# A change to a kernel

A Trainium2 kernel in raw Bass. Each change is traced through the code before it is run; then its result is given, and at the end why.

## The inputs

The reference program's inputs, by name, type and shape:

~~~text
L0_attn_x: float32 [4, 512, 1024]
L0_attn_w_qkv: float32 [1536, 1024]
L0_attn_b_qkv: float32 [1536]
L0_attn_w_o: float32 [1024, 1024]
L0_attn_b_o: float32 [1024]
L0_ffn_gate_w: float32 [8, 1024]
L0_ffn_base_w: float32 [1024, 1024]
L0_ffn_base_b: float32 [1024]
L0_ffn_lora_A: float32 [8, 16, 1024]
L0_ffn_lora_B: float32 [8, 1024, 16]
~~~

## The kernel

This version passes the check below. Parts that the changes do not touch are left out, as marked.

~~~python
from contextlib import ExitStack
import concourse.bass as bass
from concourse import mybir
F32 = mybir.dt.float32
F32R = mybir.dt.float32r
BF16 = mybir.dt.bfloat16
ALU = mybir.AluOpType
ACT = mybir.ActivationFunctionType
AX_X = mybir.AxisListType.X
P = 128
D = 1024
KC = D // P
BATCH, SEQ = 4, 512
NT = BATCH * SEQ // P
TT = SEQ // P
HEADS, KV, HD = 32, 8, 32
REP = HEADS // KV
# ... lines 18 to 20 left out
NG = BATCH * KV
EXP, RANK = 8, 16
ER = EXP * RANK
AGW = EXP + ER
# ... lines 25 to 28 left out
HALF = 512
MASKED = -1.0e30
STACKS = (0, REP, 1, 2, 3)
ST = 3 * HD
OUT_SPLIT = (KC + 1) * D
PIECE = OUT_SPLIT // NG
# ... lines 35 to 38 left out
def wait(eng, sem, value):
    if not (isinstance(value, int) and value <= 0):
        eng.wait_ge(sem, value)
def wait_apart(eng, sem, value, passed):
    if not (isinstance(value, int) and value <= 0):
        if not isinstance(value, int):
            eng.compute_val(value)
            eng.wait_ge(*passed)
# ... lines 47 to 52 stand in the diff
    with eng.Fori(lo // 2, hi // 2) as i:
        for j in range(2):
            step(2 * i + j, j)
    for n in range(hi, last):
        step(n, n % 2)
def build(nc, x, w_qkv, b_qkv, w_out, b_o, w_ffn, b_ffn, cos_t, sin_t, ident_h, causal_h, before_h, out):
    qkv_scratch = nc.dram_tensor("qkv_scratch", [NT, P, QKV], F32).ap()
    att_scratch = nc.dram_tensor("att_scratch", [NG // KV, KV, P, SEQ], F32).ap()
    with ExitStack() as ctx:
# ... lines 62 to 65 left out
        def sem(name):
            return ctx.enter_context(nc.semaphore(name))
        class Map:
            def __init__(self, at):
                self.at = at
            def __call__(self, name, shape, dtype=F32):
                size = mybir.dt.size(dtype)
                for n in shape[1:]:
                    size *= n
                t = nc.alloc_sbuf_tensor_at(name, shape, dtype, offset=self.at)
                self.at += -(-size // 32) * 32
                assert self.at <= limit, (name, self.at - limit)
                return t
# ... lines 79 to 85 left out
        before = m("before", [P, EXP, EXP])
# ... lines 87 to 91 left out
        ln_nm = [m(f"ln_nm{j}", [P, 1]) for j in range(2)]
        ln_ve = [m(f"ln_ve{j}", [P, 1]) for j in range(2)]
        ln_mm = [m(f"ln_mm{j}", [P, 1]) for j in range(2)]
        minus_half = m("minus_half", [P, 1])
        minus_one = m("minus_one", [P, 1])
        eps_col = m("eps_col", [P, 1])
        common_end = m.at
        phase1_at = common_end
        m = Map(phase1_at)
        wq_h = m("wq_h", [P, KC, QKV], F32R)
        wq_l = m("wq_l", [P, KC, QKV], F32R)
        wq_raw = [m(f"wq_raw{j}", [P, QKV]) for j in range(WQ_RING)]
        wq_end = m.at
        m = Map(phase1_at)
# ... lines 106 to 115 stand in the diff
        att = [m(f"att{j}", [P, SEQ]) for j in range(2)]
        raw_at = m.at
        grp = [m(f"grp{j}", [P, TT, GW]) for j in range(2)]
        stack = [m(f"stack{j}", [P, TT, REP + 1, ST], F32R) for j in range(2)]
        raw_limit = m.at
# ... lines 121 to 131 stand in the diff
        xt_l = [m(f"xt_l{j}", [P, KC, P], F32R) for j in range(2)]
        qkv = [m(f"qkv{j}", [P, KV, GW]) for j in range(2)]
        qkv_end = m.at
        m = Map(phase3_at)
        x1 = [m(f"x1_{j}", [P, D]) for j in range(2)]
# ... lines 137 to 143 stand in the diff
        m = Map(raw_at)
        raw_f = [m(f"raw_f{j}", [P, FW]) for j in range(WF_RING)]
        assert m.at <= raw_limit
        m = Map(raw_at)
        xt2_h = m("xt2_h", [P, KC, P], F32R)
        xt2_l = m("xt2_l", [P, KC, P], F32R)
# ... lines 150 to 156 left out
        for c in range(1, KC - 2):
            wf_l[c] = m(f"wf_l{c}", [P, FW], F32R)
        m = Map(max(m.at, phase2_end, qkv_end))
        tables_at = m.at
        at_in = m("at_in", [P, KC, P])
        at_h = m("at_h", [P, KC, P], F32R)
# ... lines 163 to 172 stand in the diff
        gate_w = m("gate_w", [P, EXP])
        gate_s = m("gate_s", [P, 1])
        gate_r = m("gate_r", [P, 1])
        m = Map(tables_at)
        rope_c = m("rope_c", [P, KV, REP + 1, HD])
        rope_s = m("rope_s", [P, KV, REP + 1, HD])
# ... lines 179 to 181 left out
        bank = [ctx.enter_context(nc.psum_tensor(f"bank{i}", [P, HALF], F32)) for i in range(8)]
        ident_loaded = sem("ident_loaded")
        row_loaded = sem("row_loaded")
        late_loaded = sem("late_loaded")
        const_ready = sem("const_ready")
# ... lines 187 to 194 left out
        xt_ps = sem("xt_ps")
        xt_hi = sem("xt_hi")
        xt_ready = sem("xt_ready")
        proj_ps = sem("proj_ps")
        qkv_step = sem("qkv_step")
# ... lines 200 to 206 left out
        split_lo = sem("split_lo")
# ... lines 208 to 210 left out
        row_max_0 = sem("row_max_0")
        row_max = sem("row_max")
        shift_step = sem("shift_step")
        shift_ps = sem("shift_ps")
        shift_sb = sem("shift_sb")
# ... lines 216 to 220 left out
        pv_ps = sem("pv_ps")
        att_ready = sem("att_ready")
# ... lines 223 to 228 left out
        at_hi = sem("at_hi")
        at_ready = sem("at_ready")
        o_ps = sem("o_ps")
# ... lines 232 to 250 left out
        N_LATE = 3
        FIRST_X = (x_loaded[0], 16)
        @block.sync
        def _(sp):
# ... lines 255 to 260 left out
            def load_x(t, j):
                wait_apart(sp, xn_ready, t - 1, FIRST_X)
                sp.dma_start(x_in[j][:], x[t]).then_inc(x_loaded[j], 16)
            for c in range(WQ_RING, KC):
                if c == KC - 1:
                    load_x(2, 0)
                sp.wait_ge(wq_ready, c - WQ_RING + 1)
                sp.dma_start(wq_raw[c % WQ_RING][:], w_qkv[:, c, :]).then_inc(wq_loaded[c % WQ_RING], 16)
            sp.dma_start(bq_row[:], b_qkv[0].partition_broadcast(P)).then_inc(row_loaded, 16)
            sp.dma_start(cos_sb[:], cos_t).then_inc(row_loaded, 16)
# ... lines 271 to 276 stand in the diff
            def store_qkv(t, j):
# ... lines 278 to 285 stand in the diff
            def load_group(n, j):
                b, g = group(n)
                wait_apart(sp, split_hi, 3 * (n - 1), FIRST_X)
                wait(sp, split_lo, 2 * (n - 1))
                if isinstance(n, int):
                    for i in range(2):
                        sp.wait_ge(qkv_stored[i], 16 * TT // 2 * (b + 1))
                src = qkv_scratch.rearrange("(b t) p (g c) -> b g p t c", t=TT, c=GW)[b, g]
                sp.dma_start(grp[j][:], src).then_inc(grp_loaded[j], 16)
            def load_v(n, j):
                b, g = group(n)
                wait_apart(sp, pv_ps, n - 1, FIRST_X)
# ... lines 298 to 303 left out
            def store_att(n, j):
                b, g = group(n)
                wait_apart(sp, att_ready, n + 1, FIRST_X)
                sp.dma_start(att_scratch[b, g], att[j][:]).then_inc(att_stored[j], 16)
            def io2(n, j):
                if live(n + 3, 2, NG):
                    load_group(n + 3, 1 - j)
                if live(n - 2, 0, NG):
                    store_att(n - 2, j)
                if live(n + 2, 2, NG):
# ... lines 314 to 332 stand in the diff
                    wait(sp, att_stored[i], 16 * KV // 2 * (t // TT + 1))
                src = att_scratch.rearrange("b g p (t c) -> b t p g c", c=P)[t // TT, t % TT]
                sp.dma_start(at_in[:], src).then_inc(att_loaded, 16)
# ... lines 336 to 338 left out
            def load_ffn(c):
                wait(sp, wf_ready, c - WF_RING + 1)
                sp.dma_start(raw_f[c % WF_RING][:], w_ffn[:, c, :]).then_inc(wf_loaded[c % WF_RING], 16)
            def store_out(t, j):
                wait_apart(sp, z_step, 7 * t + 7, FIRST_X)
# ... lines 344 to 349 stand in the diff
                load_ffn(c)
            io2(NG, 0)
# ... lines 352 to 358 stand in the diff
                    load_att(t + 2)
                if live(t - 1, 0, NT):
                    store_out(t - 1, 1 - j)
                if live(t + 2, 0, NT):
                    load_res(t + 2)
            run_steps(sp, 0, 2, NT - 2, NT + 1, io3)
# ... lines 365 to 367 left out
        def _(pool):
            def scale_and_shift(j, count, before_it):
                nc.gpsimd.tensor_tensor(ln_ve[j][:], ln_mv[j][:, 1:2], eps_col[:], ALU.add).then_inc(count, 1)
                nc.gpsimd.tensor_tensor(ln_mm[j][:], ln_mv[j][:, 0:1], minus_one[:], ALU.mult).then_inc(count, 1)
                pool.wait_ge(count, before_it + 1)
                nc.gpsimd.tensor_tensor(ln_rs[j][:], ln_ve[j][:], minus_half[:], ALU.pow).then_inc(count, 1)
                pool.wait_ge(count, before_it + 3)
# ... lines 375 to 391 left out
            def piece_hi(n, j):
                wait_apart(pool, wo_loaded[j], 16 * (n // 2) + 16, (half_set, 3))
                nc.gpsimd.tensor_copy(wo_h[:, bass.ds(n * PIECE, PIECE)], wo_raw[j][:]).then_inc(wo_hi, 1)
            def piece_lo(n, j):
                hi = wo_h[:, bass.ds(n * PIECE, PIECE)]
                lo = wo_l[:, bass.ds(n * PIECE, PIECE)]
                pool.wait_ge(wo_hi, n + 1)
                nc.gpsimd.tensor_tensor(lo, wo_raw[j][:], hi.bitcast(F32), ALU.subtract).then_inc(wo_ready, 1)
            def split_group(n, j):
                pool.wait_ge(split_hi, 3 * n + 3)
                qk = grp[j][:, :, 0:QKW].rearrange("p t (h c) -> p t h c", c=HD)
                hi = stack[j][:, :, :, 0:HD].bitcast(F32)
# ... lines 404 to 407 left out
            def step2(n, j):
                if live(n + 2, 0, NG):
                    split_group(n + 2, j)
                mask(n, j, 0)
                mask(n, j, 1)
                piece_hi(n, j)
                mask(n, j, 2)
                piece_lo(n, j)
                mask(n, j, 3)
# ... lines 417 to 437 left out
        def _(act):
            def normalise1(t, j):
                act.wait_ge(ln1_norm, 4 * t + 4)
                wait(act, xt_ps, t - 1)
                nc.scalar.activation(xn[j][:], x_in[j][:], ACT.Identity, bias=ln_nm[j][:], scale=ln_rs[j][:]
                                     ).then_inc(xn_ready, 1)
            def transposed1(t, j):
                wait(act, proj_ps, 3 * (t - 1))
                act.wait_ge(xt_ps, t + 1)
                for h in range(2):
                    last = nc.scalar.copy(xt_h[j][:, 4 * h:4 * h + 4, :].rearrange("p c t -> p (c t)"), bank[h][:])
                last.then_inc(xt_hi, 1)
            def step1(t, j):
                if live(t + 1, 0, NT):
                    transposed1(t + 1, 1 - j)
                if live(t + 2, 0, NT):
                    normalise1(t + 2, j)
            normalise1(0, 0)
            for c in range(KC):
                act.wait_ge(wq_loaded[c % WQ_RING], 16 * (c // WQ_RING + 1))
                nc.scalar.copy(wq_h[:, c, :], wq_raw[c % WQ_RING][:]).then_inc(wq_hi, 1)
# ... lines 459 to 464 left out
            normalise1(3, 1)
            transposed1(2, 0)
# ... lines 467 to 474 stand in the diff
                nc.scalar.copy(dst, bank[0][0:ST, :]).then_inc(stack_sb, 1)
            def shift_to_stack(n, j, h):
                if h == 0:
                    act.wait_ge(shift_ps, n + 1)
                nc.scalar.copy(q_t[j][ST:P, h, :], bank[0][HD * h:HD * h + HD, :]).then_inc(shift_sb, 1)
            def exps(n, j, h, parts):
                for part in parts:
# ... lines 482 to 488 stand in the diff
                    act.wait_ge(score_ps, UNITS * n + i + 1)
                    nc.scalar.activation(prob[j][:, h, lo:lo + w], bank[4 + i % 2][:, 0:w], ACT.Exp,
                                         scale=INV_SQRT_HD).then_inc(prob_ready, 1)
            def step2(n, j):
                here, after = live(n, 0, NG), live(n + 1, 0, NG)
# ... lines 494 to 519 left out
                first_stack(0)
                exps_of(3, 0, 1, 2)
# ... lines 522 to 527 stand in the diff
                nc.scalar.activation(y[:], y[:], ACT.Identity, bias=ln_nm[0][:], scale=ln_rs[0][:]
                                     ).then_inc(y_norm, 1)
            def normalise_x1(t, j):
                act.wait_ge(y_scale, 8 * t + 8)
                nc.scalar.activation(y[:], x1[j][:], ACT.Identity, bias=ln_nm[0][:], scale=ln_rs[0][:]
                                     ).then_inc(y_norm, 1)
            def transposed2(t):
                act.wait_ge(xt2_ps, t + 1)
                for h in range(2):
                    last = nc.scalar.copy(xt2_h[:, 4 * h:4 * h + 4, :].rearrange("p c t -> p (c t)"), bank[2 + h][:])
                last.then_inc(xt2_hi, 1)
            def gate(t):
                act.wait_ge(gate_step, 12 * t + 2)
                nc.scalar.activation(gate_e[:], logit[:], ACT.Exp, bias=neg_top[:]).then_inc(gate_exp, 1)
            def low_to_sbuf(t):
                act.wait_ge(low_ps, t + 1)
                nc.scalar.copy(low_h[:], bank[7][:, 0:P]).then_inc(low_hi, 1)
            def normalise_z(t, j):
                act.wait_ge(z_scale, 4 * t + 4)
# ... lines 547 to 556 stand in the diff
                if live(t + 1, 0, NT):
                    normalise_y(t + 1)
# ... lines 559 to 572 stand in the diff
        def _(dve):
            def statistics(src, j, count, before_it):
                for h in range(2):
                    nc.vector.bn_stats(ln_st[j][:, h, :], src[:, HALF * h:HALF * h + HALF]).then_inc(count, 1)
                wait_apart(dve, count, before_it + 2, FIRST_X)
                nc.vector.bn_aggr(ln_mv[j][:], ln_st[j][:]).then_inc(count, 1)
            def stats1(t, j):
                dve.wait_ge(x_loaded[j], 16 * (t // 2) + 16)
                wait(dve, xn_ready, t - 1)
                statistics(x_in[j], j, ln1_step, 3 * t)
            def lo1(t, j):
                dve.wait_ge(xt_hi, t + 1)
                for h in range(2):
                    part = slice(4 * h, 4 * h + 4)
                    last = nc.vector.tensor_tensor(
                        xt_l[j][:, part, :].rearrange("p c t -> p (c t)"), bank[h][:],
                        xt_h[j][:, part, :].rearrange("p c t -> p (c t)").bitcast(F32), ALU.subtract)
                last.then_inc(xt_ready, 1)
            def bias(t, j):
                wait(dve, qkv_stored[j], 16 * (t // 2))
                flat = qkv[j][:].rearrange("p g c -> p (g c)")
                for n in range(3):
                    dve.wait_ge(proj_ps, 3 * t + n + 1)
                    cols = slice(HALF * n, HALF * n + HALF)
                    nc.vector.tensor_tensor(flat[:, cols], bank[2 + 3 * j + n][:], bq_row[:, cols], ALU.add
                                            ).then_inc(qkv_step, 1)
            def rope(t, j):
                qk = qkv[j][:, :, 0:QKW].rearrange("p g (h c) -> p g h c", c=HD)
                half = HD // 2
                tt = t % TT
                def table(tab, lo, hi):
                    row = tab[:, bass.ds(tt, 1), lo:hi]
                    return row.unsqueeze(1).broadcast_to([P, KV, REP + 1, hi - lo])
                dve.wait_ge(qkv_step, 7 * t + 3)
                nc.vector.tensor_tensor(rope_c[:], qk, table(cos_sb, 0, HD), ALU.mult).then_inc(qkv_step, 1)
                nc.vector.tensor_tensor(rope_s[:, :, :, 0:half], qk[:, :, :, half:HD], table(sin_sb, 0, half),
                                        ALU.mult).then_inc(qkv_step, 1)
                nc.vector.tensor_tensor(rope_s[:, :, :, half:HD], qk[:, :, :, 0:half], table(sin_sb, half, HD),
                                        ALU.mult).then_inc(qkv_step, 1)
# ... lines 612 to 619 stand in the diff
            stats1(0, 0)
            stats1(1, 1)
            for c in range(KC):
                dve.wait_ge(wq_hi, c + 1)
                nc.vector.tensor_tensor(wq_l[:, c, :], wq_raw[c % WQ_RING][:], wq_h[:, c, :].bitcast(F32),
                                        ALU.subtract).then_inc(wq_ready, 1)
                if c == 0:
                    lo1(0, 0)
                elif c == 2:
                    lo1(1, 1)
                elif c == 6:
                    stats1(2, 0)
            stats1(3, 1)
# ... lines 633 to 638 stand in the diff
            dve.wait_ge(ident_loaded, 16)
            nc.vector.tensor_copy(ident_r[:], ident[:]).then_inc(const_ready, 1)
            nc.vector.tensor_copy(ident_b[:], ident[:]).then_inc(const_ready, 1)
            nc.vector.tensor_copy(causal_b[:], causal[:]).then_inc(const_ready, 1)
# ... lines 643 to 649 stand in the diff
                qk = grp[j][:, :, 0:QKW].rearrange("p t (h c) -> p t h c", c=HD)
                q, k = qk[:, :, 0:REP, :], qk[:, :, REP, :]
                def slot(i):
                    return stack[j][:, :, :, HD * i:HD * i + HD]
                nc.vector.tensor_copy(slot(0), qk).then_inc(split_hi, 1)
                nc.vector.tensor_copy(slot(2)[:, :, 0:REP, :], q).then_inc(split_hi, 1)
                nc.vector.tensor_copy(slot(1)[:, :, REP, :], k).then_inc(split_hi, 1)
            def maxima(n, i):
                h, part = i // 3, i % 3
                if i == 0:
                    wait(dve, shift_step, 2 * n)
                dve.wait_ge(row_ps, UNITS * n + i + 1)
# ... lines 662 to 671 stand in the diff
                nc.vector.tensor_copy(shift[:, :, :, 0], neg_max[:]).then_inc(shift_step, 1)
                dve.wait_ge(shift_step, 2 * n + 1)
                nc.vector.tensor_tensor(shift[:, :, :, 1], neg_max[:], shift[:, :, :, 0].bitcast(F32),
                                        ALU.subtract).then_inc(shift_step, 1)
            def turn_denominators(n):
                dve.wait_ge(den_ps, n + 1)
                nc.vector.transpose(den_t[:], bank[7][:]).then_inc(den_step, 1)
            def invert_denominators(n):
                dve.wait_ge(den_step, 3 * n + 1)
                nc.vector.reciprocal(den_r[:], den_t[:, 0:SEQ:HD]).then_inc(den_step, 1)
            def spread_inverses(n):
                dve.wait_ge(den_step, 3 * n + 2)
                nc.vector.transpose(den_i[:].rearrange("p (b c) -> p b c", c=HD),
                                    den_r[:].unsqueeze(2).broadcast_to([P, SEQ // HD, HD])).then_inc(den_step, 1)
            def quotient(n, j):
                dve.wait_ge(den_step, 3 * n + 3)
                dve.wait_ge(pv_ps, n + 1)
                wait(dve, att_stored[j], 16 * (n // 2))
                nc.vector.tensor_tensor(att[j][:], bank[6][:], den_i[:], ALU.mult).then_inc(att_ready, 1)
            def step2(n, j):
                after, before_it = live(n + 1, 0, NG), live(n - 1, 0, NG)
# ... lines 693 to 707 left out
                if before_it:
                    spread_inverses(n - 1)
                maxima_of(8, 9, 10, 11)
# ... lines 711 to 730 stand in the diff
                for n in range(2):
                    dve.wait_ge(o_ps, 2 * t + n + 1)
                    cols = slice(HALF * n, HALF * n + HALF)
                    nc.vector.tensor_tensor(y[:, cols], bank[n][:], bo_row[:, cols], ALU.add).then_inc(y_step, 1)
                dve.wait_ge(y_step, s + 2)
                statistics(y, 0, y_step, s + 2)
            def residual1(t, j):
                s = 9 * t
                dve.wait_ge(res_loaded, 16 * t + 16)
                dve.wait_ge(y_norm, 2 * t + 1)
                wait(dve, z_step, 7 * (t - 1))
                nc.vector.tensor_tensor(x1[j][:], y[:], x_res[:], ALU.add).then_inc(y_step, 1)
                dve.wait_ge(y_step, s + 6)
                statistics(x1[j], 0, y_step, s + 6)
            def lo2(t):
                dve.wait_ge(xt2_hi, t + 1)
                for h in range(2):
                    part = slice(4 * h, 4 * h + 4)
                    last = nc.vector.tensor_tensor(
                        xt2_l[:, part, :].rearrange("p c t -> p (c t)"), bank[2 + h][:],
                        xt2_h[:, part, :].rearrange("p c t -> p (c t)").bitcast(F32), ALU.subtract)
                last.then_inc(xt2_ready, 1)
            def gate(t):
# ... lines 754 to 781 left out
                wait(dve, low_ps, t)
                step(nc.vector.tensor_tensor(low[:], bank[4][:, EXP:AGW].rearrange("p (e r) -> p e r", r=RANK),
                                             gate_w[:].unsqueeze(2).broadcast_to([P, EXP, RANK]), ALU.mult))
            def low_lo(t):
                dve.wait_ge(low_hi, t + 1)
                nc.vector.tensor_tensor(low_l[:], bank[7][:, 0:P], low_h[:].bitcast(F32), ALU.subtract
                                        ).then_inc(low_ready, 1)
            def ffn_sum(t, j):
                s = 7 * t
                dve.wait_ge(lora_ps, t + 1)
                wait(dve, out_stored[j], 16 * (t // 2))
                for b, (at, w) in enumerate(FFN_COLS):
                    lo = max(at, AGW)
                    cols = slice(lo - AGW, at + w - AGW)
                    nc.vector.tensor_tensor(z[j][:, cols], bank[4 + b][:, lo - at:w], bf_row[:, cols], ALU.add
                                            ).then_inc(z_step, 1)
                dve.wait_ge(z_step, s + 3)
                statistics(z[j], 1, z_step, s + 3)
            def residual2(t, j):
# ... lines 801 to 810 stand in the diff
                if live(t - 1, 0, NT):
                    residual2(t - 1, 1 - j)
                if live(t + 2, 0, NT):
                    split_att(t + 2)
                if live(t + 1, 0, NT):
# ... lines 816 to 831 stand in the diff
            mm = nc.tensor.matmul
            def product(dst, a_h, a_l, w_h, w_l, start, stop):
                mm(dst, a_h, w_h, start=start, stop=False, skip_group_check=True)
                mm(dst, a_l, w_h, start=False, stop=False, skip_group_check=True)
                return mm(dst, a_h, w_l, start=False, stop=stop, skip_group_check=True)
            def transpose1(t, j):
                pe.wait_ge(xn_ready, t + 1)
                wait(pe, xt_ready, t)
                for c in range(KC):
                    last = nc.tensor.transpose(bank[c // 4][:, P * (c % 4):P * (c % 4) + P],
                                               xn[j][:, P * c:P * c + P], ident[:])
                last.then_inc(xt_ps, 1)
            def project_chunk(t, j, n, c):
                cols = slice(HALF * n, HALF * n + HALF)
                return product(bank[2 + 3 * j + n][:], xt_h[j][:, c, :], xt_l[j][:, c, :],
                               wq_h[:, c, cols], wq_l[:, c, cols], c == 0, c == KC - 1)
            def project_part(t, j, c):
                if c == 0:
                    pe.wait_ge(xt_ready, t + 1)
                pe.wait_ge(wq_ready, c + 1)
                for n in range(3):
# ... lines 853 to 869 stand in the diff
            transpose1(1, 1)
            project_part(0, 0, 1)
            for c in range(2, KC):
                project_part(0, 0, c)
                project_part(1, 1, c - 2)
# ... lines 875 to 882 stand in the diff
                    pe.wait_ge(split_lo, 2 * n + 2)
                wait(pe, stack_sb, 5 * n + s)
                if s == 2:
                    wait(pe, shift_sb, 4 * n)
                head = STACKS[s]
                for tt in range(TT):
                    last = nc.tensor.transpose(bank[0][0:ST, P * tt:P * tt + P].bitcast(F32R),
                                               stack[j][:, tt, head, :], ident_r[:])
                last.then_inc(stack_ps, 1)
            def shift_transpose(n):
                pe.wait_ge(shift_step, 2 * n + 2)
                pe.wait_ge(stack_sb, min(5 * n + 7, 5 * NG) if isinstance(n, int) else 5 * n + 7)
                for tt in range(TT):
                    last = nc.tensor.transpose(bank[0][:, P * tt:P * tt + P].bitcast(F32R),
                                               shift[:, tt, :, :].rearrange("p h c -> p (h c)"), ident_r[:])
# ... lines 898 to 904 stand in the diff
                else:
                    wait(pe, row_max_0, UNITS * (before_it + 1) + i - 2)
                for qb, at in (((0, 0), (1, 2 * P)), ((2, 0),), ((3, 0),))[part]:
                    w = max(P * (qb + 1), 2 * P)
                    mm(bank[1 + part][:, at:at + w], q_t[j][0:ST, h, P * qb:P * qb + P], k_t[j][0:ST, 0:w],
                       start=True, stop=False, skip_group_check=True)
                    diag = slice(at + P * qb, at + P * qb + P)
                    last = mm(bank[1 + part][:, diag], ident_b[:], causal_b[:], start=False, stop=True,
                              skip_group_check=True)
# ... lines 914 to 921 stand in the diff
                    last = mm(bank[4 + i % 2][:, at:at + w], k_t[j][:, P * kc:P * kc + P], q_t[j][:, h, q0:SEQ],
                              start=True, stop=True, skip_group_check=True)
                last.then_inc(score_ps, 1)
            def weigh(n, j, kc, values):
                if kc == 0:
                    if values:
                        wait(pe, att_ready, n)
                        pe.wait_ge(v_loaded[j], 16 * (n // 2) + 16)
                    else:
                        pe.wait_ge(prob_masked, 8 * n + 8)
                        wait(pe, den_step, 3 * n - 2)
                at = (0, 512, 896, 1280)[kc]
                w = SEQ - P * kc
                dst = bank[6] if values else bank[7]
                for h in range(REP):
                    last = mm(dst[HD * h:HD * h + HD, P * kc:SEQ], v_sb[j][:, kc, :] if values else ones[:],
# ... lines 938 to 970 stand in the diff
                pe.wait_ge(y_norm, 2 * t + 2)
                wait(pe, xt2_ready, t)
                for c in range(KC):
                    last = nc.tensor.transpose(bank[2 + c // 4][:, P * (c % 4):P * (c % 4) + P],
                                               y[:, P * c:P * c + P], ident[:])
                last.then_inc(xt2_ps, 1)
            def ffn(t):
                pe.wait_ge(xt2_ready, t + 1)
                wait(pe, z_step, 7 * (t - 1) + 3)
                for b, (at, w) in enumerate(FFN_COLS):
                    for c in range(KC):
                        if isinstance(t, int) and t == 0 and b == 0:
                            pe.wait_ge(wf_ready, c + 1)
                        last = product(bank[4 + b][:, 0:w], xt2_h[:, c, :], xt2_l[:, c, :], wf_h[c][:, at:at + w],
                                       wf_l[c][:, at:at + w], c == 0, False)
                    last.then_inc(ffn_ps, 1)
            def transpose_low(t):
                pe.wait_ge(gate_step, 12 * t + 12)
                wait(pe, low_ready, t)
                nc.tensor.transpose(bank[7][:, 0:P], low[:].rearrange("p e r -> p (e r)"), ident[:]).then_inc(low_ps, 1)
            def lora(t):
                pe.wait_ge(low_ready, t + 1)
                for b, (at, w) in enumerate(FFN_COLS):
                    lo = max(at, AGW)
                    cols = slice(KC * D + lo - AGW, KC * D + at + w - AGW)
                    last = product(bank[4 + b][:, lo - at:w], low_h[:], low_l[:], wo_h[:, cols], wo_l[:, cols],
# ... lines 997 to 1004 stand in the diff
                if live(t - 1, 0, NT):
                    lora(t - 1)
                if live(t + 1, 2, NT):
# ... lines 1008 to 1016 stand in the diff
def kernel(L0_attn_x, L0_attn_w_qkv, L0_attn_b_qkv, L0_attn_w_o, L0_attn_b_o, L0_ffn_gate_w, L0_ffn_base_w,
           L0_ffn_base_b, L0_ffn_lora_A, L0_ffn_lora_B):
# ... lines 1019 to 1023 left out
    order = []
# ... lines 1025 to 1029 left out
    order = np.concatenate(order)
# ... lines 1031 to 1062 left out
~~~

## The check

Each version is built for the chip and then run in the instruction-level simulator with its race detector on. The run must end, and the outputs must be finite and agree with the reference within bounds. A version can fail by a data race, a semaphore race, a deadlock, NaN or inf, wrong values, a read of memory that it has not written, or a refusal by the build. The simulator fills memory that was never written with NaN and refuses most reads of bytes that still belong to an earlier tile.

## Change 1, to the kernel above

~~~diff
--- before.py
+++ after.py
@@ -47,6 +47,8 @@
         eng.wait_ge(sem, value)
 def live(n, lo, hi):
     return not isinstance(n, int) or lo <= n < hi
+def only(n, value):
+    return isinstance(n, int) and n == value
 def run_steps(eng, first, lo, hi, last, step):
     for n in range(first, lo):
         step(n, n % 2)
@@ -106,10 +108,7 @@
         wo_h = m("wo_h", [P, OUT_SPLIT], F32R)
         wo_l = m("wo_l", [P, OUT_SPLIT], F32R)
         phase3_at = m.at
-        q_t = [m(f"q_t{j}", [P, REP, SEQ], F32R) for j in range(2)]
-        shift = m("shift", [P, TT, REP, HD], F32R)
-        neg_max = m("neg_max", [P, TT, REP])
-        den_r = m("den_r", [P, SEQ // HD])
+        prob = [m("prob0", [P, REP, 1408])]
         z_at = m.at
         den_t = m("den_t", [P, SEQ])
         den_i = m("den_i", [P, SEQ])
@@ -121,11 +120,15 @@
         v_sb = [m(f"v_sb{j}", [P, TT, HD]) for j in range(2)]
         wo_raw = [m(f"wo_raw{j}", [P, PIECE]) for j in range(2)]
         k_t = [m(f"k_t{j}", [P, SEQ], F32R) for j in range(2)]
-        assert m.at >= wq_end
-        prob_at = m.at
-        prob = [m(f"prob{j}", [P, REP, 1408]) for j in range(2)]
+        den_r = m("den_r", [P, SEQ // HD])
+        m.at = max(m.at, wq_end)
+        x_at = m.at
+        q_t = [m(f"q_t{j}", [P, REP, SEQ], F32R) for j in range(2)]
+        shift = m("shift", [P, TT, REP, HD], F32R)
+        neg_max = m("neg_max", [P, TT, REP])
+        prob.append(m("prob1", [P, REP, 1408]))
         phase2_end = m.at
-        m = Map(prob_at)
+        m = Map(x_at)
         x_in = [m(f"x_in{j}", [P, D]) for j in range(2)]
         xn = [m(f"xn{j}", [P, D]) for j in range(2)]
         xt_h = [m(f"xt_h{j}", [P, KC, P], F32R) for j in range(2)]
@@ -137,7 +140,13 @@
         y = m("y", [P, D])
         wf_h, wf_l = [None] * KC, [None] * KC
         wf_h[0] = m("wf_h0", [P, FW], F32R)
+        at1_l = m("at1_l", [P, KC, P], F32R)
+        low = m("low", [P, EXP, RANK])
+        later = m("later", [P, EXP, EXP])
+        equal = m("equal", [P, EXP, EXP])
         assert m.at <= z_at
+        m = Map(phase3_at + D * 4)
+        at1_h = m("at1_h", [P, KC, P], F32R)
         m = Map(z_at)
         z = [m(f"z{j}", [P, D]) for j in range(2)]
         assert m.at <= raw_at
@@ -163,10 +172,7 @@
         at_l = m("at_l", [P, KC, P], F32R)
         x_res = m("x_res", [P, D])
         wf_l[0] = m("wf_l0", [P, FW], F32R)
-        low = m("low", [P, EXP, RANK])
         logit = m("logit", [P, EXP])
-        later = m("later", [P, EXP, EXP])
-        equal = m("equal", [P, EXP, EXP])
         rank = m("rank", [P, EXP])
         neg_top = m("neg_top", [P, 1])
         gate_e = m("gate_e", [P, EXP])
@@ -271,6 +277,7 @@
             sp.dma_start(sin_sb[:], sin_t).then_inc(row_loaded, 16)
             sp.dma_start(causal[:], causal_h).then_inc(row_loaded, 16)
             load_x(3, 1)
+            load_x(4, 0)
             sp.dma_start(before[:], before_h[0].partition_broadcast(P)).then_inc(late_loaded, 16)
             sp.dma_start(bo_row[:], b_o[0].partition_broadcast(P)).then_inc(late_loaded, 16)
             sp.dma_start(bf_row[:], b_ffn[0].partition_broadcast(P)).then_inc(late_loaded, 16)
@@ -278,8 +285,8 @@
                 wait_apart(sp, qkv_step, 7 * t + 7, FIRST_X)
                 sp.dma_start(qkv_scratch[t], qkv[j][:].rearrange("p g c -> p (g c)")).then_inc(qkv_stored[j], 16)
             def io1(t, j):
-                if live(t + 2, 4, NT):
-                    load_x(t + 2, j)
+                if live(t + 3, 5, NT):
+                    load_x(t + 3, 1 - j)
                 store_qkv(t, j)
             def group(n):
                 return n // KV, n % KV
@@ -314,19 +321,21 @@
                     load_piece(n + 2, j)
                 if live(n + 1, 2, NG):
                     load_v(n + 1, 1 - j)
-            run_steps(sp, 0, 2, NT - 2, NT - 2, io1)
+            run_steps(sp, 0, 2, NT - 4, NT - 4, io1)
             load_piece(0, 0)
             load_piece(1, 1)
             load_group(0, 0)
             load_group(1, 1)
             load_v(0, 0)
             load_v(1, 1)
-            io1(NT - 2, 0)
+            for t in range(NT - 4, NT - 1):
+                io1(t, t % 2)
             io2(-1, 1)
+            io2(0, 0)
             store_qkv(NT - 1, 1)
             for i in range(2):
                 sp.wait_ge(qkv_stored[i], 16 * (NT // 2))
-            run_steps(sp, 0, 2, NG - 4, NG, io2)
+            run_steps(sp, 1, 2, NG - 4, NG, io2)
             def load_att(t):
                 wait_apart(sp, at_ready, t, FIRST_X)
                 for i in range(2):
@@ -344,6 +353,7 @@
                 sp.dma_start(out[t], z[j][:]).then_inc(out_stored[j], 16)
             load_att(0)
             load_res(0)
+            load_att(1)
             sp.wait_ge(stack_ps, 5 * NG)
             sp.wait_ge(split_lo, 2 * NG)
             for c in range(WF_RING):
@@ -352,7 +362,6 @@
             io2(NG + 1, 1)
             for c in range(WF_RING, KC):
                 load_ffn(c)
-            load_att(1)
             load_res(1)
             def io3(t, j):
                 if live(t + 2, 0, NT):
@@ -467,8 +476,11 @@
             run_steps(act, 2, 2, NT - 2, NT, step1)
             def split_att(t):
                 act.wait_ge(att_loaded, 16 * t + 16)
-                wait(act, o_ps, 2 * t)
-                nc.scalar.copy(at_h[:], at_in[:]).then_inc(at_hi, 1)
+                if only(t, 1):
+                    nc.scalar.copy(at1_h[:], at_in[:]).then_inc(at_hi, 1)
+                else:
+                    wait(act, o_ps, 2 * t)
+                    nc.scalar.copy(at_h[:], at_in[:]).then_inc(at_hi, 1)
             def stack_to_sbuf(n, j, s):
                 act.wait_ge(stack_ps, 5 * n + s + 1)
                 dst = k_t[j][0:ST, :] if STACKS[s] == REP else q_t[j][0:ST, STACKS[s], :]
@@ -482,7 +494,7 @@
                     i = 3 * h + part
                     if i == 0:
                         wait(act, pv_ps, n - 1)
-                        if isinstance(n, int) and n == 1:
+                        if only(n, 1):
                             for k in range(2):
                                 act.wait_ge(qkv_stored[k], 16 * (NT // 2))
                     lo, w = ((0, 512), (512, 384), (896, 512))[part]
@@ -522,6 +534,8 @@
                 first_stack(1)
             run_steps(act, -2, 2, NG - 2, NG - 1, step2)
             split_att(0)
+            act.wait_ge(pv_ps, NG - 1)
+            split_att(1)
             step2(NG - 1, 1)
             def normalise_y(t):
                 act.wait_ge(y_scale, 8 * t + 4)
@@ -547,10 +561,13 @@
                 nc.scalar.activation(z[j][:], z[j][:], ACT.Identity, bias=ln_nm[1][:], scale=ln_rs[1][:]
                                      ).then_inc(z_norm, 1)
             def step3(t, j):
+                if only(t, NT - 1):
+                    low_to_sbuf(t - 1)
                 if live(t, 0, NT):
                     transposed2(t)
                 if live(t - 1, 0, NT):
-                    low_to_sbuf(t - 1)
+                    if not only(t, NT - 1):
+                        low_to_sbuf(t - 1)
                     normalise_z(t - 1, 1 - j)
                 if live(t + 2, 0, NT):
                     split_att(t + 2)
@@ -559,14 +576,14 @@
                     normalise_x1(t + 1, 1 - j)
                 if live(t, 0, NT):
                     gate(t)
+            normalise_y(0)
             act.wait_ge(pv_ps, NG)
             act.wait_ge(wo_ready, NG)
             for c in range(KC):
                 act.wait_ge(wf_loaded[c % WF_RING], 16 * (c // WF_RING + 1))
                 nc.scalar.copy(wf_h[c][:], raw_f[c % WF_RING][:]).then_inc(wf_hi, 1)
-            split_att(1)
-            normalise_y(0)
-            normalise_x1(0, 0)
+                if c == 1:
+                    normalise_x1(0, 0)
             act.wait_ge(wf_ready, KC)
             run_steps(act, 0, 2, NT - 2, NT + 1, step3)
         @block.vector
@@ -612,8 +629,9 @@
                 dve.wait_ge(qkv_step, 7 * t + 6)
                 nc.vector.tensor_tensor(qk, rope_c[:], rope_s[:], ALU.add).then_inc(qkv_step, 1)
             def step1(t, j):
-                lo1(t + 1, 1 - j)
-                if live(t + 2, 0, NT):
+                if live(t + 1, 4, NT):
+                    lo1(t + 1, 1 - j)
+                if live(t + 2, 5, NT):
                     stats1(t + 2, j)
                 bias(t, j)
                 rope(t, j)
@@ -633,6 +651,8 @@
             lo1(2, 0)
             dve.wait_ge(row_loaded, 16 * N_ROWS)
             bias(0, 0)
+            lo1(3, 1)
+            stats1(4, 0)
             rope(0, 0)
             bias(1, 1)
             rope(1, 1)
@@ -643,7 +663,7 @@
             nc.vector.memset(ones[:], 1.0).then_inc(const_ready, 1)
             for j in range(2):
                 nc.vector.memset(k_t[j][ST:P, :].bitcast(F32), 1.0).then_inc(const_ready, 1)
-            run_steps(dve, 2, 2, NT - 2, NT - 2, step1)
+            run_steps(dve, 2, 4, NT - 2, NT - 2, step1)
             def split(n, j):
                 dve.wait_ge(grp_loaded[j], 16 * (n // 2) + 16)
                 wait(dve, stack_ps, 5 * (n - 1))
@@ -662,10 +682,10 @@
                 for qb, at in (((0, 0), (1, 2 * P)), ((2, 0),), ((3, 0),))[part]:
                     last = nc.vector.tensor_reduce(neg_max[:, qb, h:h + 1], bank[1 + part][:, at:at + P * (qb + 1)],
                                                    AX_X, ALU.max, negate=True)
-                last.then_inc(row_max_0 if isinstance(n, int) and n == 0 else row_max, 1)
+                last.then_inc(row_max_0 if only(n, 0) else row_max, 1)
             def split_maxima(n):
                 wait(dve, shift_ps, n)
-                if isinstance(n, int) and n == 0:
+                if only(n, 0):
                     dve.wait_ge(row_max_0, UNITS)
                 else:
                     dve.wait_ge(row_max, UNITS * (n - 1) + UNITS)
@@ -711,20 +731,23 @@
                 if after:
                     split_maxima(n + 1)
             split(0, 0)
-            step1(NT - 2, 0)
-            split(1, 1)
-            bias(NT - 1, 1)
+            lo1(NT - 1, 1)
+            bias(NT - 2, 0)
             nc.vector.memset(shift[:].bitcast(F32), 0.0).then_inc(const_ready, 1)
             dve.wait_ge(const_ready, 7)
+            rope(NT - 2, 0)
+            split(1, 1)
             step2(-1, 1)
+            bias(NT - 1, 1)
+            step2(0, 0)
             rope(NT - 1, 1)
-            run_steps(dve, 0, 4, NG - 2, NG, step2)
+            run_steps(dve, 1, 4, NG - 2, NG, step2)
             def split_att(t):
                 dve.wait_ge(at_hi, t + 1)
-                nc.vector.tensor_tensor(at_l[:], at_in[:], at_h[:].bitcast(F32), ALU.subtract).then_inc(at_ready, 1)
+                hi, lo = (at1_h, at1_l) if only(t, 1) else (at_h, at_l)
+                nc.vector.tensor_tensor(lo[:], at_in[:], hi[:].bitcast(F32), ALU.subtract).then_inc(at_ready, 1)
             split_att(0)
-            step2(NG, 0)
-            step2(NG + 1, 1)
+            split_att(1)
             def project_sum(t):
                 s = 9 * t
                 wait(dve, xt2_ps, t)
@@ -801,10 +824,13 @@
                 dve.wait_ge(z_norm, t + 1)
                 nc.vector.tensor_tensor(z[j][:], z[j][:], x1[j][:], ALU.add).then_inc(z_step, 1)
             def step3(t, j):
+                if only(t, NT - 1):
+                    low_lo(t - 1)
                 if live(t, 0, NT):
                     lo2(t)
                 if live(t - 1, 0, NT):
-                    low_lo(t - 1)
+                    if not only(t, NT - 1):
+                        low_lo(t - 1)
                     ffn_sum(t - 1, 1 - j)
                 if live(t + 1, 0, NT):
                     project_sum(t + 1)
@@ -816,16 +842,17 @@
                     residual1(t + 1, 1 - j)
                 if live(t, 0, NT):
                     gate(t)
+            dve.wait_ge(late_loaded, 16 * N_LATE)
+            project_sum(0)
+            residual1(0, 0)
+            step2(NG, 0)
+            step2(NG + 1, 1)
             for c in range(KC):
                 dve.wait_ge(wf_hi, c + 1)
                 nc.vector.tensor_tensor(wf_l[c][:], raw_f[c % WF_RING][:], wf_h[c][:].bitcast(F32), ALU.subtract
                                         ).then_inc(wf_ready, 1)
-            dve.wait_ge(late_loaded, 16 * N_LATE)
             for j in range(2):
                 dve.wait_ge(att_stored[j], 16 * (NG // 2))
-            project_sum(0)
-            split_att(1)
-            residual1(0, 0)
             run_steps(dve, 0, 4, NT - 2, NT + 1, step3)
         @block.tensor
         def _(pe):
@@ -853,17 +880,17 @@
                     last = project_chunk(t, j, n, c)
                     if c == KC - 1:
                         last.then_inc(proj_ps, 1)
-            def project(t, j):
-                pe.wait_ge(xt_ready, t + 1)
+            def project_bank(t, j, n):
+                if n == 0:
+                    pe.wait_ge(xt_ready, t + 1)
+                pe.wait_ge(qkv_step, 7 * (t - 2) + n + 1)
+                for c in range(KC):
+                    last = project_chunk(t, j, n, c)
+                last.then_inc(proj_ps, 1)
+            def step1(t, j):
+                transpose1(t + 1, 1 - j)
                 for n in range(3):
-                    pe.wait_ge(qkv_step, 7 * (t - 2) + n + 1)
-                    for c in range(KC):
-                        last = project_chunk(t, j, n, c)
-                    last.then_inc(proj_ps, 1)
-            def step1(t, j):
-                if live(t + 1, 0, NT):
-                    transpose1(t + 1, 1 - j)
-                project(t, j)
+                    project_bank(t, j, n)
             pe.wait_ge(ident_loaded, 16)
             transpose1(0, 0)
             project_part(0, 0, 0)
@@ -875,8 +902,7 @@
             transpose1(2, 0)
             for c in range(KC - 2, KC):
                 project_part(1, 1, c)
-            run_steps(pe, 2, 2, NT - 2, NT, step1)
-            pe.wait_ge(const_ready, 6)
+            run_steps(pe, 2, 2, NT - 2, NT - 1, step1)
             def stack_transpose(n, j, s):
                 if s == 0:
                     pe.wait_ge(split_hi, 3 * n + 3)
@@ -898,7 +924,7 @@
                 last.then_inc(shift_ps, 1)
             def row_scores(before_it, j, i):
                 h, part = i // 3, i % 3
-                if part == 0:
+                if isinstance(before_it, int) and (before_it < 0 or part == 0 and before_it == NG - 2):
                     pe.wait_ge(stack_sb, 5 * before_it + 7 + h)
                 if not isinstance(before_it, int) or UNITS * before_it + i - 2 > 0:
                     pe.wait_ge(row_max, UNITS * before_it + i - 2)
@@ -914,8 +940,10 @@
                 last.then_inc(row_ps, 1)
             def scores(n, j, i):
                 h, part = i // 3, i % 3
-                if part == 0:
+                if part == 0 and (h == 0 or only(n, NG - 1)):
                     pe.wait_ge(shift_sb, 4 * n + h + 1)
+                if only(n, 0) and i == 1:
+                    pe.wait_ge(qkv_step, 7 * (NT - 1) + 3)
                 wait(pe, prob_ready, UNITS * n + i - 1)
                 for kc, at, q0 in (((0, 0, 0),), ((1, 0, P),), ((2, 0, 2 * P), (3, 2 * P, 2 * P)))[part]:
                     w = SEQ - q0
@@ -938,33 +966,52 @@
                               prob[j][:, h, at:at + w], start=(kc == 0), stop=(kc == TT - 1), skip_group_check=True)
                 if kc == TT - 1:
                     last.then_inc(pv_ps if values else den_ps, 1)
-            order = ("T0 D0 C0 R0 C1 D1 R1 C2 R2 S2 C3 D2 R3 C4 S3 R4 C5 D3 R5 C6 R6 S4 V0 C7 R7 C8 N0 R8 C9 "
+            order = ("T0 D0 C0 R0 C1 D1 R1 C2 R2 S2 C3 D2 S3 R3 C4 R4 C5 D3 R5 S4 C6 R6 V0 C7 R7 C8 N0 R8 C9 "
                      "R9 C10 R10 C11 N1 R11 V1 V2 V3").split()
+            def unit(what, n, j):
+                kind, i = what[0], int(what[1:])
+                if kind == "S" and live(n + 1, 0, NG):
+                    stack_transpose(n + 1, 1 - j, i)
+                if kind == "N" and live(n + 2, 0, NG):
+                    stack_transpose(n + 2, j, i)
+                if kind == "R" and live(n + 1, 0, NG):
+                    row_scores(n, 1 - j, i)
+                if kind == "T" and live(n, 0, NG):
+                    shift_transpose(n)
+                if kind == "C" and live(n, 0, NG):
+                    scores(n, j, i)
+                if kind in "DV" and live(n - 1, 0, NG):
+                    weigh(n - 1, 1 - j, i, kind == "V")
             def step2(n, j):
-                before_it, here, after = live(n - 1, 0, NG), live(n, 0, NG), live(n + 1, 0, NG)
                 for what in order:
-                    kind, i = what[0], int(what[1:])
-                    if kind == "S" and after:
-                        stack_transpose(n + 1, 1 - j, i)
-                    if kind == "N" and live(n + 2, 0, NG):
-                        stack_transpose(n + 2, j, i)
-                    if kind == "R" and after:
-                        row_scores(n, 1 - j, i)
-                    if kind == "T" and here:
-                        shift_transpose(n)
-                    if kind == "C" and here:
-                        scores(n, j, i)
-                    if kind in "DV" and before_it:
-                        weigh(n - 1, 1 - j, i, kind == "V")
+                    unit(what, n, j)
+            pe.wait_ge(const_ready, 6)
+            step2(-2, 0)
+            project_bank(NT - 1, 1, 0)
             pe.wait_ge(qkv_step, 7 * (NT - 2) + 3)
-            run_steps(pe, -2, 2, NG - 2, NG + 1, step2)
+            last_tile = [(n, c) for n in range(1, 3) for c in range(KC)]
+            for what in order:
+                if what[0] in "RSN":
+                    unit(what, -1, 1)
+                if what[0] == "R":
+                    for n, c in last_tile[:2 if what == "R0" else 1]:
+                        last = project_chunk(NT - 1, 1, n, c)
+                        if c == KC - 1:
+                            last.then_inc(proj_ps, 1)
+                    del last_tile[:2 if what == "R0" else 1]
+            for n, c in last_tile:
+                last = project_chunk(NT - 1, 1, n, c)
+                if c == KC - 1:
+                    last.then_inc(proj_ps, 1)
+            run_steps(pe, 0, 2, NG - 2, NG, step2)
             def project_out(t, n):
                 if n == 0:
                     pe.wait_ge(at_ready, t + 1)
                 wait(pe, y_step, 9 * (t - 1) + n + 1)
                 for c in range(KC):
                     cols = slice(D * c + HALF * n, D * c + HALF * n + HALF)
-                    last = product(bank[n][:], at_h[:, c, :], at_l[:, c, :], wo_h[:, cols], wo_l[:, cols],
+                    hi, lo = (at1_h, at1_l) if only(t, 1) else (at_h, at_l)
+                    last = product(bank[n][:], hi[:, c, :], lo[:, c, :], wo_h[:, cols], wo_l[:, cols],
                                    c == 0, c == KC - 1)
                 last.then_inc(o_ps, 1)
             def transpose2(t):
@@ -997,8 +1044,10 @@
                                    False, True)
                 last.then_inc(lora_ps, 1)
             def step3(t, j):
+                if only(t, NT - 1):
+                    transpose_low(t - 1)
                 transpose2(t)
-                if live(t - 1, 0, NT):
+                if not only(t, NT - 1) and live(t - 1, 0, NT):
                     transpose_low(t - 1)
                 if live(t + 1, 2, NT):
                     project_out(t + 1, 0)
@@ -1008,9 +1057,13 @@
                     project_out(t + 1, 1)
                 ffn(t)
             pe.wait_ge(wo_ready, NG)
-            for t in range(2):
-                for n in range(2):
-                    project_out(t, n)
+            pe.wait_ge(shift_sb, 4 * NG)
+            for n in range(2):
+                project_out(0, n)
+            step2(NG, 0)
+            for n in range(2):
+                project_out(1, n)
+            pe.wait_ge(att_ready, NG)
             run_steps(pe, 0, 2, NT - 2, NT, step3)
             transpose_low(NT - 1)
             lora(NT - 1)
~~~

### Trace

1. Hunks in order.
- `only` helper added.
- Map: `prob[0]` replaces `q_t/shift/neg_max/den_r` at `phase3_at`. `den_r` follows `k_t`. `q_t`, `shift`, `neg_max`, `prob1` go to `x_at`, which phase 1's `x_in`, `xn`, `xt_h`, `xt_l`, `qkv` share.
- `at1_h`, `at1_l` added; `low`, `later`, `equal` move into the area before `z_at`.
- SP: `load_x` one tile earlier; `io1`/`io2` reordered at the phase border; `load_att(1)` earlier.
- ACT: `split_att(1)` uses `at1_h`, after `pv_ps >= NG-1`; `normalise_y(0)` earlier; `low_to_sbuf` order in the last tile.
- DVE: `lo1(3)`, `stats1(4)` earlier; border reordered (`split`, `lo1`, `bias`, `rope`, `step2`); phase 3 start reordered.
- PE: `project_bank`; `step2(-2)` ahead of tile 15's projection; that projection interleaved with step -1; waits thinned in `row_scores` and `scores`; order string; step NG between the first two output projections; last-tile `transpose_low`.

2. Overlay at `x_at`, bytes from it. `q_t` 0–16384, `shift` 16384–18432, `neg_max` to 18496, `prob1` to 41024. Phase 1: `x_in` 0–8192, `xn` 8192–16384, `xt_h0` 16384–20480, `xt_h1` to 24576, `xt_l` to 32768, `qkv0` to 38912, `qkv1` to 45056. Does the `shift` memset hit `xt_h0` while tile 14 is projected? DVE runs `bias(NT - 2, 0)` first, which waits `proj_ps` up to 45, all three banks of tile 14. `neg_max` is written later still. `prob1` is covered by `only(n, 1)` with `qkv_stored` 128 on both semaphores. `q_t0` over `x_in` and `q_t1` over `xn` are written by ACT after `transposed1(15)` waited `xt_ps >= 16`.

3. `prob0` sits at 73728–96256 above `phase1_at`, inside `wq_l` (49152–98304). The first exp waits `score_ps >= 1`, and C0 is issued after all of tile 15's matmuls; the Trainium skill states that MATMULs complete in program order. No conflict remains there.

4. `x_in` prefetch: `load_x(4, 0)` waits `xn_ready >= 3`, so tile 2 has left `x_in[0]`. In the loop, t=5: `load_x(8, 0)` waits 7, tile 6 done. Last: t=12 loads 15 after `xn_ready >= 14`. Sound.

5. DVE start: `lo1(3,1)` waits `xt_hi >= 4`. ACT's `transposed1(3)` waits `proj_ps >= 6`, PE's `transpose1(3)` waits `xt_ready >= 3` given by `lo1(2,0)`; neither needs `rope(0)`. `stats1(4)` waits `xn_ready >= 3`. Then `step1(2)` skips both early items and `step1(3)` does `lo1(4)` and `stats1(5)`; counters stay in sequence. No cycle.

6. Thinned waits. `row_scores` for group n+1, head h, needs `stack_sb >= 5(n+1)+2+h`. R0: T0 waits `5n+7`. R3: S3 now precedes it and waits 5(n+1)+3. R6: S4 precedes, waits 5(n+1)+4. R9: N0 precedes, waits 5(n+2). For n = NG-2, where N0 is absent, the explicit wait remains. `scores` for h >= 1: S2 precedes C3 and waits `shift_sb >= 4(n+1)`; the last group keeps `only(n, NG - 1)`. All closed.

7. Border on PE. Before: `transpose1(15)`, `project(14)`, `project(15)` with `pe.wait_ge(xt_ready, t + 1)`, that is 16, and only then `step2(-2)`. Now `step1(14)` does `transpose1(15)` and the banks of tile 14; next come `pe.wait_ge(const_ready, 6)`, `step2(-2, 0)` and only afterwards `project_bank(NT - 1, 1, 0)`, which holds the wait on `xt_ready >= 16`. What does `step2(-2)` touch?

In it, S, R, T, C and D/V are all off (n+1 = -1, n = -2). N0 and N1 are live, since n+2 = 0. N0 runs `stack_transpose(0, 0, 0)`, which writes `bank[0][0:ST, ...]`, four transposes over all 512 columns.

8. Is bank 0 free then? `transpose1(15)` put tile 15's transposed input in banks 0 and 1. Its readers are ACT's `transposed1(15)`, `nc.scalar.copy(xt_h..., bank[h][:])`, and DVE's `lo1(15, 1)`, which reads `bank[h][:]` in a subtract. N0's waits: `split_hi >= 3`, `split_lo >= 2`; `wait(pe, stack_sb, 5 * n + s)` has value 0 and emits nothing; s is not 2, so no `shift_sb`.

Could `split_hi >= 3` imply `lo1(15)`? DVE's text is `split(0, 0)` and then `lo1(NT - 1, 1)`, so the split comes first. `split_lo` is raised by Pool's split after `split_hi`; its printed wait is `split_hi`, upstream of `lo1(15)` too. `const_ready >= 6` comes from copies and memsets before the DVE tile loop.

Could the projection of tile 14 imply it? It waits `xt_ready >= 15` (`lo1(14)`) and `qkv_step` up to 7*12+3 = 87, both before `lo1(15)` on DVE. Nothing waits on `xt_hi >= 16` from PE either.

So N0's write to bank 0 is unordered against both the ACT copy and the DVE subtract of bank 0. The 72 matmuls of tile 14 normally give time, but that is duration, not order. The Trainium skill's PSUM page asks for semaphore guarding by bank and quadrant, and says that a PE write against a ScalarE or VectorE access there is not arbitrated; partitions 0–95 are shared here.

9. N1, `stack_transpose(0, 0, 1)`, waits `stack_sb >= 1`. ACT's stack copy comes after `transposed1(15)` on ACT, so that wait closes the ACT read, but only from N1 on; it says nothing of DVE. The `xt_ready >= 16` wait in `project_bank(15)` arrives after both writes.

10. Rest of the border. C1 for n=0 writes bank 5, and `pe.wait_ge(qkv_step, 7 * (NT - 1) + 3)` covers tile 15's banks 5–7; bank 4 is covered by `7 * (NT - 2) + 3`. DVE reaches `bias(15)` after `step2(-1)`, whose row scores PE interleaves with that tile's matmuls, and `lo1(15)` is early on DVE; no cycle on the printed lines. SP's `io2(0, 0)` before `store_qkv(15)`: `load_group(3)` needs splits of group 1. `load_piece(2)` is partly unseen; if it awaits Pool's piece 0, that needs scores of group 0, available after `bias(15)`, not after the store. No cycle seen.

11. Phase 3. `at1_h` at `phase3_at + 4096` lies within `prob0` (8192 bytes end < 22528). The last even group, 30, is read by weigh(30); `act.wait_ge(pv_ps, NG - 1)` is 31, so group 30's weighing is complete. `at1_l` follows on DVE through `at_hi`. `project_out(0)` on banks 0, 1 waits `shift_sb >= 4 * NG`, after the last bank 0 copy. The last-tile `transpose_low` order agrees on PE, ACT and DVE. Nothing certain is found here.

12. The one open fault is bank 0 at the phase border: PE's first stack transpose overwrites tile 15's transpose without awaiting `lo1(15)` or its ACT copy. It lies on every schedule as missing order, so the race detector is expected to report it; with the simulator's timing the values might well survive. The forecast is a data race.

Verdict before the run: it fails with a data race (chance of passing: 10 in 100).

### Result

The version failed with a data race.

~~~text
PsumBankConflict: PSUM bank conflict (core 0): PE WRITE(bank0) and the earlier Activation READ(bank0) both use PSUM bank 0, partitions 0-31, and nothing orders them: the earlier instruction is Activation instruction #55 and engine PE is only synchronized with Activation instructions through #54.
Prior Instruction I-1152 : ACT TensorCopy wait:S[xt_ps]>=16 out=[dt.float32r@xt_h1_107_set:[[1024, 128], [1, 512]]] in=[dt.float32@bank0_set:[[512, 128], [1, 512]]] 
Current Instruction I-3610 :  PE Matmult wait:S[split_lo]>=2 out=[dt.float32r@bank0_set:[[512, 96], [1, 128]]] in=[dt.float32r@ident_r_50_set:[[128, 128], [1, 128]], dt.float32r@stack0_88_set:[[1920, 128], [1, 96]]] start_tensor_calc=True stop_tensor_calc=True is_transpose=True tile_size=(128, 128) tile_position=(0, 0) 
~~~

## Trying a fix

Steps 8 and 12 found it: I-3610, waiting `split_lo` >= 2, is N0's transpose; I-1152, Activation #55, waiting `xt_ps` >= 16, is `transposed1(15)`'s bank 0 copy. PE must await `lo1(15)`, which follows that copy. A second printed ordering fault, on ACT, is mended too.

~~~diff
--- before.py
+++ after.py
@@ -535,7 +535,7 @@
             run_steps(act, -2, 2, NG - 2, NG - 1, step2)
             split_att(0)
+            step2(NG - 1, 1)
             act.wait_ge(pv_ps, NG - 1)
             split_att(1)
-            step2(NG - 1, 1)
             def normalise_y(t):
                 act.wait_ge(y_scale, 8 * t + 4)
@@ -987,4 +987,5 @@
                     unit(what, n, j)
             pe.wait_ge(const_ready, 6)
+            pe.wait_ge(xt_ready, NT)
             step2(-2, 0)
             project_bank(NT - 1, 1, 0)
~~~

`xt_ready` >= 16 covers both readers of bank 0; `lo1(15)` needs nothing from `step2(-2)`. Hidden behind the race: ACT waited `pv_ps` >= 31 before `step2(31)`, but V3 of group 30 follows C11, which waits `prob_ready` >= 382, counting exponentials likely issued only by ACT's `step2(31)`: a deadlock. The move keeps the `prob0` guard before `at1_h`. Left-out ACT order around S4 and C6 is the remaining risk; passing is more likely than not. Chance of passing: 77 in 100.

The patched version failed with a data race.

~~~text
RaceCondition: Single-core race (core 0)
WRITE(wf_h3_135) without proper synchronization with prior op READ(den_r_96) which is DVE instruction #1017, but this WRITE is only synchronized with DVE instructions through #1014.
Prior Instruction I-2493 : DVE StreamTranspose wait:S[den_step]>=95 out=[dt.float32@den_i_83_set:[[512, 128], [1, 512]]] in=[dt.float32@den_r_96_set:[[16, 128], [1, 16], [0, 32]]]  update:S[den_step]++1
Current Instruction I-1507 : ACT TensorCopy wait:S[wf_loaded3]>=16 out=[dt.float32r@wf_h3_135_set:[[1160, 128], [1, 1160]]] in=[dt.float32@raw_f3_126_set:[[1160, 128], [1, 1160]]]  update:S[wf_hi]++1
~~~

### A second try, on top of the first

The first fault is gone, and another that it hid now shows: phase 3 is reached. I-2493, DVE #1017, is `spread_inverses(31)`: it waits `den_step` >= 3*31 + 2 = 95 and reads `den_r`. I-1507 is ACT's copy for c = 3, waiting only `wf_loaded3` >= 16, into `wf_h3`. Change 1 moved `den_r` behind `k_t`, where `wf_h3` likely overlays it, and put DVE's `step2(NG, 0)` after `residual1(0, 0)`. ACT's `pv_ps` >= NG and `wo_ready` >= NG order PE and Pool, not DVE's last denominators; `y_scale` stems from DVE work before `step2(NG, 0)`. ACT must await `den_step` >= 3 * NG = 96. One wait before the loop covers every `wf_h` copy whatever the left-out addresses.

~~~diff
--- before.py
+++ after.py
@@ -580,4 +580,5 @@
             act.wait_ge(pv_ps, NG)
             act.wait_ge(wo_ready, NG)
+            act.wait_ge(den_step, 3 * NG)
             for c in range(KC):
                 act.wait_ge(wf_loaded[c % WF_RING], 16 * (c // WF_RING + 1))
~~~

The 96th increment is the spread transpose's own, so its read of `den_r` is complete before any `wf_h` write. No cycle appears: DVE reaches `step2(NG, 0)` after `residual1(0, 0)`, which needs `normalise_y(0)`, issued ahead of the new wait, and PE's step NG needs nothing from the weight loop. `z` over `att` and `den_i` stays guarded by `att_stored`. The left-out addresses could still hide another overlap, yet passing is likely. Chance of passing: 80 in 100.

The patched version passed the check.

The run confirms the three hunks together, in the simulator; the patched version was not run on a chip. The move of `step2(NG - 1, 1)`, argued partly from left-out lines, was tested by no run alone. The `den_step` wait closes the race but orders more than needed: `wf_h0`, placed in `prob0`, and `normalise_x1(0, 0)` wait too. Keeping `den_r` clear of the `wf_h` tiles would remove this race without that wait.

## Why change 1 failed

A wait for a write's inputs does not release its target unless it also covers the target's last readers. In the earlier kernel `project(15)`'s `xt_ready` wait preceded that transpose, and `den_r` lay past `wf_h0`, below `z_at`. The Trainium skill says PSUM is not arbitrated: a chip can report a collision with wrong data, or the readers get wrong data if PE writes first (not run). Reused SBUF that another engine writes needs a wait that is ordered after its last reader; that reader's own count is one such wait.

The trace in hindsight. The forecast of a data race was right, and steps 7 and 8 decided it. Step 12 is false where it calls bank 0 the one open fault: the first try's run showed a second race, on `den_r`. Step 1 notes that `den_r` now follows `k_t`, but steps 2 and 11 do not check that place against the `wf_h` tiles.

Step 8 also claims the unordered DVE subtract of `lo1(15)`; the message names only the ACT read, but the same missing wait leaves both open.

A likely hang was missed in step 11, which checks `act.wait_ge(pv_ps, NG - 1)` only for coverage. That wait stood before ACT's `step2(NG - 1, 1)`, while PE's `V3` of group 30 comes after `C11` of group 31, which needs ten exps of group 31. ACT's step body is left out, so this rests on those exps being in that step; no run showed the hang.

Step 10 leans on the unseen `load_piece`. Step 12's surviving values are a guess.

To carry over. When work is moved ahead of a block that held a wait, list every PSUM bank and SBUF tile the moved work writes, and check that the waits that now precede each write on its engine cover the last accesses on each other engine, not only the moved work's inputs. When a tile is moved, do the same for every earlier or later tile on its new bytes.
